# A change to a kernel

A Trainium2 kernel in Tile for eight cores. Each change is traced through the code before it is run; then its result is given, and at the end why.

## The inputs

From the reference program:

~~~python
kernel_name = 'mk_seq_preln_d1_jaxref_r8_99ad74'
_drawn_inputs = setup_float32
def setup_float32(seed: int=0):
    np.random.seed(seed)
    _w = jnp.asarray
    def _L0_attn_setup():
        import jax, jax.numpy as jnp
        import numpy as np
        import math
        HIDDEN = 512
        NUM_HEADS = 32
        HEAD_DIM = HIDDEN // NUM_HEADS
        SCALE = 1.0 / HEAD_DIM
        def _alibi_slopes(n_heads: int) -> np.ndarray:
            cp2 = 2 ** math.floor(math.log2(n_heads))
            base = 2 ** (-2 ** (-(math.log2(cp2) - 3)))
            slopes = base ** np.arange(1, cp2 + 1, dtype=np.float32)
            if cp2 != n_heads:
                extra_base = 2 ** (-2 ** (-(math.log2(2 * cp2) - 3)))
                n_rem = min(cp2, n_heads - cp2)
                extra = extra_base ** np.arange(1, 1 + 2 * n_rem, 2, dtype=np.float32)
                slopes = np.concatenate([slopes, extra])
            return slopes.astype(np.float32)
        key = jax.random.key(0)
        k1, k2, k3, k4, k5 = jax.random.split(key, 5)
        B, S = (2, 256)
        return {'hidden_states': jax.random.normal(k1, (B, S, HIDDEN), dtype=jnp.float32), 'w_attn': jax.random.normal(k2, (HIDDEN, 3 * HIDDEN), dtype=jnp.float32) * 0.02, 'b_attn': jnp.zeros((3 * HIDDEN,), dtype=jnp.float32), 'w_proj': jax.random.normal(k3, (HIDDEN, HIDDEN), dtype=jnp.float32) * 0.02, 'b_proj': jnp.zeros((HIDDEN,), dtype=jnp.float32)}
    _L0_attn_in = _L0_attn_setup()
    def _L0_ffn_setup():
        import jax, jax.numpy as jnp
        import numpy as np
        HIDDEN = 512
        INTER = 1376
        key = jax.random.key(0)
        k0, k1, k2, k3 = jax.random.split(key, 4)
        scale_h = 1.0 / np.sqrt(HIDDEN)
        scale_i = 1.0 / np.sqrt(INTER)
        return {'x': jax.random.normal(k0, (4, 32, HIDDEN), dtype=jnp.float32), 'w_gate': jax.random.normal(k1, (INTER, HIDDEN), dtype=jnp.float32) * scale_h, 'w_up': jax.random.normal(k2, (INTER, HIDDEN), dtype=jnp.float32) * scale_h, 'w_down': jax.random.normal(k3, (HIDDEN, INTER), dtype=jnp.float32) * scale_i}
    _L0_ffn_in = _L0_ffn_setup()
    _d = {'L0_attn_hidden_states': _L0_attn_in['hidden_states'], 'L0_attn_w_attn': _L0_attn_in['w_attn'], 'L0_attn_b_attn': _L0_attn_in['b_attn'], 'L0_attn_w_proj': _L0_attn_in['w_proj'], 'L0_attn_b_proj': _L0_attn_in['b_proj'], 'L0_ffn_w_gate': _L0_ffn_in['w_gate'], 'L0_ffn_w_up': _L0_ffn_in['w_up'], 'L0_ffn_w_down': _L0_ffn_in['w_down']}
    _x0 = _d['L0_attn_hidden_states']
    _d['L0_attn_hidden_states'] = jax.random.normal(jax.random.fold_in(jax.random.key(0), 1), (4, 512, 512), dtype=_x0.dtype)
    del _x0
    return _d
def setup_float32(seed=0):
    import zlib
    import numpy as np
    out = dict(_drawn_inputs(seed))
    spreads = {'L0_attn_b_attn': (0.0, 0.1), 'L0_attn_b_proj': (0.0, 0.1)}
    factors = {}
    for name, (base, spread) in spreads.items():
        noise = np.random.default_rng([zlib.crc32(name.encode()), seed]).standard_normal(out[name].shape)
        drawn = base * np.exp(spread * noise) if base else spread * noise
        out[name] = jnp.asarray(drawn.astype(out[name].dtype))
    for name, factor in factors.items():
        out[name] = (out[name] * factor).astype(out[name].dtype)
    return out
def setup_inputs():
    return {k: jnp.asarray(v).astype(jnp.bfloat16) for k, v in setup_float32(0).items()}
~~~

## The kernel

This version passes the check below.

~~~python
import numpy as np
import ml_dtypes
import concourse.bass as bass
import concourse.tile as tile
from concourse import mybir
from concourse.kernels.custom_comms.operand import get_peer_info
from concourse.libnrt import PhysicalAddress, logical_to_physical_core_id
F32 = mybir.dt.float32
BF16 = mybir.dt.bfloat16
ACT = mybir.ActivationFunctionType
ALU = mybir.AluOpType
PSUM = bass.MemoryType.PSUM
ENG = mybir.EngineType
S, H, NH, HD, P = 512, 512, 32, 16, 128
NL = 16
NIT = 11
VC = 17
LIMIT = 15.0
WIDE = range(6, 20)
EPS = 1e-5
GROUP = [list(range(8))]
UNITS = (
    (("full", 0, 0), ("last", 0, 1), ("full", 1, 0)),
    (("full", 0, 0), ("full", 0, 1), ("full", 0, 2), ("last", 0, 3), ("full", 1, 2), ("full", 1, 0), ("full", 1, 1)),
)
def input_shard_spec():
    batch = ("core_a", "core_b")
    return {
        "L0_attn_hidden_states": (batch, None, None),
        "L0_ffn_w_gate": (None, batch),
        "L0_ffn_w_up": (None, batch),
        "L0_ffn_w_down": (batch, None),
    }
def _slopes():
    return ((2.0 ** (-0.25)) ** np.arange(1, NH + 1, dtype=np.float64)).reshape(2, 1, NL)
def _decay_table():
    sl = _slopes()
    p = np.arange(P).reshape(1, P, 1)
    lift = np.maximum(0.0, 127.0 * sl - 43.0)
    tab = np.ones((2, P, 6, NL))
    tab[1, :32, 5, :] = 0.0
    tab[:, :, 0, :] = np.exp(sl * (p - 127) + lift)
    for d in range(1, 4):
        tab[:, :, d, :] = np.exp(-128.0 * d * sl)
    tab[:, :, 4, :] = sl
    return tab.astype(np.float32)
def _rel_table():
    q = np.arange(S).reshape(S, 1)
    k = np.arange(S).reshape(1, S)
    rel = np.where(k <= q, (k - q).astype(np.float64), -1e30)
    return rel.reshape(4, P, S).astype(np.float32)
def _code_tables():
    lam = 64.0
    p = np.arange(P)
    bits = np.stack([(p >> b) & 1 for b in range(7)]).astype(np.float64)
    kc = np.zeros((16, P))
    kc[0:7], kc[7:14], kc[14] = bits, 1.0 - bits, 1.0
    qc = lam * kc
    qc[14] = -7.0 * lam
    rows = np.arange(P)
    k_out = np.zeros((P, 2, 4, P))
    q_out = np.zeros((P, 2, 2, 4, P))
    for r in rows:
        k_out[r] = kc[r % 16]
        q_out[r, :, (r // 16) % 2, :, :] = qc[r % 16]
    return k_out.astype(ml_dtypes.bfloat16), q_out.astype(ml_dtypes.bfloat16)
def _head_blocks():
    m = np.zeros((P, 8), dtype=np.float32)
    for p in range(P):
        m[p, p // 16] = 1.0 / 16.0
    return m.astype(ml_dtypes.bfloat16)
def _head_masks():
    m = np.zeros((P, 2), dtype=np.float32)
    for p in range(P):
        m[p, (p // 16) % 2] = 1.0 / 16.0
    return m
def vidx(d, kt):
    return (0, 4, 7, 9)[d] + kt
def peer(arm, rank):
    dst = PhysicalAddress.from_phys(
        logical_to_physical_core_id(arm.logical - arm.logical % 8 + rank, 0), node_id=arm.pa.node_id
    )
    info = get_peer_info(arm.pa, dst)
    return {"pid": info.peer_pid, "routing_id": info.peer_routing_id, "dma_engine_mask": info.peer_dma_mask}
def lanes(arm, rank):
    return bin(peer(arm, rank)["dma_engine_mask"]).count("1")
def kernel(tc, ins, outs):
    nc = tc.nc
    out = outs[0]
    x = ins["L0_attn_hidden_states"]
    w_attn, b_attn = ins["L0_attn_w_attn"], ins["L0_attn_b_attn"]
    w_proj, b_proj = ins["L0_attn_w_proj"], ins["L0_attn_b_proj"]
    w_gate, w_up, w_down = ins["L0_ffn_w_gate"], ins["L0_ffn_w_up"], ins["L0_ffn_w_down"]
    ident_d = nc.inline_tensor(np.eye(P, dtype=np.float32).astype(ml_dtypes.bfloat16), name="identc")
    hm_d = nc.inline_tensor(_head_masks(), name="hmc")
    decay_d = nc.inline_tensor(_decay_table(), name="decayc")
    blk_d = nc.inline_tensor(_head_blocks(), name="blkc")
    rel_d = nc.inline_tensor(_rel_table(), name="relc")
    kcode, qcode = _code_tables()
    kcode_d = nc.inline_tensor(kcode, name="kcodec")
    qcode_d = nc.inline_tensor(qcode, name="qcodec")
    with (
        tc.tile_pool(name="const", bufs=1) as cp,
        tc.tile_pool(name="work", bufs=2) as wp,
        tc.tile_pool(name="prob", bufs=20) as pp,
        tc.tile_pool(name="psc", bufs=2, space=PSUM) as psc,
        tc.tile_pool(name="psa", bufs=2, space=PSUM) as psa,
        tc.tile_pool(name="psv", bufs=2, space=PSUM) as psv,
    ):
        xt = cp.tile([P, 4, H], BF16, name="xt")
        xv = x[0].rearrange("(t p) h -> t p h", p=P)
        for t in range(4):
            (nc.sync if t % 2 == 0 else nc.scalar).dma_start(out=xt[:, t, :], in_=xv[t])
        ident = cp.tile([P, P], BF16, name="ident")
        nc.scalar.dma_start(out=ident[:], in_=ident_d[:])
        mhalf = cp.tile([P, 2], F32, name="mhalf")
        nc.vector.memset(mhalf[:], -0.5)
        scr = cp.tile([P, 2], F32, name="scr")
        nc.scalar.activation(out=scr[:], in_=mhalf[:], func=ACT.Exp)
        par = nc.sync.snap(nc.sync.partition_id() % 2)
        wq = cp.tile([P, 4, 3, 2 * P], BF16, name="wq")
        wq_v = w_attn.rearrange("(k p) (j two c) -> two p k j c", p=P, j=3, two=2)
        wg_n = cp.tile([P, 6, P], BF16, name="wg_n")
        wu_n = cp.tile([P, 6, P], BF16, name="wu_n")
        wd_n = cp.tile([P, 768], BF16, name="wd_n")
        brow = cp.tile([1, 6, P], BF16, name="brow")
        wtab = cp.tile([P, 6, NL], F32, name="wtab")
        nc.sync.dma_start(
            out=brow[0:1, 0:2, :],
            in_=b_attn[0:H].rearrange("(two i c) -> two i c", two=2, i=2)[bass.ds(par, 1)],
        )
        for j in (0, 1):
            nc.sync.dma_start(out=wq[:, :, j, :], in_=wq_v[bass.ds(par, 1), :, :, j, :].squeeze(0))
        nc.scalar.dma_start(
            out=brow[0:1, 2:6, :].rearrange("p (i h) c -> p i h c", i=2),
            in_=b_attn[2 * H : 3 * H].rearrange("(h i c) -> i h c", h=2, i=2).unsqueeze(0),
        )
        hm = cp.tile([P, 2], F32, name="hm")
        nc.scalar.dma_start(out=hm[:], in_=hm_d[:])
        nc.sync.dma_start(out=wtab[:], in_=decay_d[bass.ds(par, 1)].squeeze(0))
        nc.sync.dma_start(out=wg_n[:], in_=w_gate[bass.ds(par * 608, 768), :].rearrange("(m p) h -> p m h", p=P))
        nc.sync.dma_start(out=wu_n[:], in_=w_up[bass.ds(par * 608, 768), :].rearrange("(m p) h -> p m h", p=P))
        nc.sync.dma_start(out=wq[:, :, 2, :], in_=wq_v[bass.ds(par, 1), :, :, 2, :].squeeze(0))
        nc.sync.dma_start(out=wd_n[:], in_=w_down[:, bass.ds(par * 608, 768)])
        xres = cp.tile([P, 2, H], BF16, name="xres")
        nc.sync.dma_start(
            out=xres[:], in_=x[0].rearrange("(c two p) h -> two p c h", two=2, p=P)[bass.ds(par, 1)].squeeze(0)
        )
        wpj = cp.tile([P, 4, H], BF16, name="wpj")
        nc.sync.dma_start(out=wpj[:], in_=w_proj.rearrange("(k p) h -> p k h", p=P))
        bpb = cp.tile([P, H], BF16, name="bpb")
        nc.sync.dma_start(out=bpb[:], in_=b_proj[:].unsqueeze(0).to_broadcast([P, H]))
        xb = cp.tile([P, 2, H], F32, name="xb")
        km = cp.tile([P, 2, 4, S], BF16, name="km")
        warm = cp.tile([P, 512], BF16, name="warm")
        nc.vector.memset(warm[:], 0.0)
        nc.gpsimd.memset(km[:, 1].bitcast(F32), 0.0)
        one = cp.tile([1, P], BF16, name="one")
        nc.vector.memset(one[:], 1.0)
        nc.vector.memset(km[:, 0].bitcast(F32), 0.0)
        vp = cp.tile([P, 10, NL, VC], BF16, name="vp")
        blk = cp.tile([P, 8], BF16, name="blk")
        nc.sync.dma_start(out=blk[:], in_=blk_d[:])
        wall = [cp.tile([P, 8, 768], BF16, name=f"wall{j}") for j in range(3)]
        xatt = [cp.tile([P, 2, 2, P], BF16, name=f"xatt{c}") for c in range(2)]
        yall = [cp.tile([P, 8, H], BF16, name="yall0")] + [cp.tile([P, 8, H // 2], BF16, name=f"yall1{h}") for h in range(2)]
        att = [cp.tile([P, 2, 2, P], BF16, name=f"att{c}") for c in range(2)]
        for t in yall[1:]:
            nc.gpsimd.memset(t[:].bitcast(F32), 0.0)
        def stoke(n):
            wu = psa.tile([P, 512], F32, name="wu", tag="acc")
            for _ in range(n):
                nc.tensor.matmul(wu[:], lhsT=warm[:, 0:P], rhs=warm[:], start=True, stop=True)
        xnT = cp.tile([P, 4, S], BF16, name="xnT")
        xst = cp.tile([P, 4, 2, 6], F32, name="xst")
        xmv = cp.tile([P, 4, 2], F32, name="xmv")
        xrs = cp.tile([P, 4], F32, name="xrs")
        def stats_x(tt, hf):
            cols = slice(256 * hf, 256 * hf + 256)
            nc.vector.bn_stats(out=xst[:, tt, hf, :], in_=xt[:, tt, cols])
        def aggr_x(tt):
            nc.vector.bn_aggr(out=xmv[:, tt, :], in_=xst[:, tt])
        def eps_x(t0, t1):
            nc.vector.tensor_scalar_add(out=xrs[:, t0:t1], in0=xmv[:, t0:t1, 1], scalar1=EPS)
        def rstd_x(t0, t1):
            nc.gpsimd.tensor_tensor(out=xrs[:, t0:t1], in0=xrs[:, t0:t1], in1=mhalf[:, 0 : t1 - t0], op=ALU.pow)
        xn_of = {}
        def norm_x(tt):
            xn = wp.tile([P, H], BF16, name="xn", tag="xn", bufs=4)
            nc.vector.tensor_scalar(
                out=xn[:], in0=xt[:, tt, :], scalar1=xmv[:, tt, 0:1], scalar2=xrs[:, tt : tt + 1], op0=ALU.subtract,
                op1=ALU.mult,
            )
            xn_of[tt] = xn
        def transpose_x(tts, pool, tag):
            pt = pool.tile([P, len(tts), 4, P], BF16, name="pt", tag=tag)
            for n, tt in enumerate(tts):
                for k in range(4):
                    nc.tensor.transpose(pt[:, n, k, :], xn_of[tt][:, k * P : (k + 1) * P], ident[:])
            return pt
        def transpose_copy(tts, pt, put):
            put(
                out=xnT[:, :, tts[0] * P : (tts[-1] + 1) * P].rearrange("p k (t q) -> p t k q", q=P),
                in_=pt[:],
            )
        qm = cp.tile([P, 2, 2, S], BF16, name="qm")
        kT = cp.tile([P, 2, S], BF16, name="kT")
        peak = cp.tile([P, 2, 2, 2], F32, name="peak")
        def spread(i, u, eng):
            toks = slice(256 * u, 256 * u + 256)
            for g in range(4):
                rows = slice(32 * g, 32 * g + 32)
                eng.tensor_copy(out=km[rows, i, g, toks], in_=kT[rows, i, toks])
        bcol = cp.tile([P, 8], F32, name="bcol")
        def bias_columns():
            pb = psa.tile([P, 6], F32, name="pbc", tag="acc")
            for n in range(6):
                nc.tensor.matmul(pb[:, n : n + 1], lhsT=brow[0:1, n, :], rhs=one[:, 0:1], start=True, stop=True)
            nc.scalar.copy(out=bcol[:, 0:6], in_=pb[:])
            nc.scalar.activation(out=bcol[:, 6:8], in_=pb[:, 0:2], func=ACT.Abs)
        acc = {}
        def proj(j, u, i):
            dst = acc[j, u, i] = (psv, psa)[j].tile([P, 256], F32, name="pqk", tag=("pv", "acc")[j])
            toks = slice(256 * u, 256 * u + 256)
            for k in range(4):
                nc.tensor.matmul(
                    dst[:], lhsT=wq[:, k, j, i * P : (i + 1) * P], rhs=xnT[:, k, toks], start=k == 0, stop=k == 3
                )
        def k_store(u, i):
            nc.scalar.copy(out=kT[:, i, 256 * u : 256 * u + 256], in_=acc[1, u, i][:])
        def q_store(u, i):
            pq = acc[0, u, i]
            nc.vector.scalar_tensor_tensor(
                out=qm[:, i, :, 256 * u : 256 * u + 256],
                in0=pq[:].unsqueeze(1).to_broadcast([P, 2, 256]),
                scalar=bcol[:, i : i + 1],
                in1=hm[:].unsqueeze(2).to_broadcast([P, 2, 256]),
                op0=ALU.add,
                op1=ALU.mult,
            )
        qb = cp.tile([P, 2, 2], F32, name="qb")
        def q_store_scalar(u, i):
            for h in range(2):
                nc.scalar.activation(
                    out=qm[:, i, h, 256 * u : 256 * u + 256], in_=acc[0, u, i][:], func=ACT.Identity,
                    bias=qb[:, i, h : h + 1], scale=hm[:, h : h + 1],
                )
        def q_peak(u, i):
            nc.vector.tensor_reduce(
                out=peak[:, u, 0, i : i + 1], in_=acc[0, u, i][:], axis=mybir.AxisListType.X, op=ALU.max,
                apply_absolute_value=True,
            )
        def k_peak(u, i):
            nc.vector.tensor_reduce(
                out=peak[:, u, 1, i : i + 1], in_=acc[1, u, i][:], axis=mybir.AxisListType.X, op=ALU.max,
                apply_absolute_value=True,
            )
        def k_peak_stored(u):
            nc.vector.tensor_reduce(
                out=peak[:, u, 1, :], in_=kT[:, :, 256 * u : 256 * u + 256], axis=mybir.AxisListType.X, op=ALU.max,
                apply_absolute_value=True,
            )
        prod = cp.tile([P, 2, 2], BF16, name="prod")
        def bound_products():
            top = cp.tile([P, 2], F32, name="top")
            nc.vector.tensor_tensor(
                out=peak[:, :, 0, :], in0=peak[:, :, 0, :], in1=bcol[:, 6:8].unsqueeze(1).to_broadcast([P, 2, 2]),
                op=ALU.add,
            )
            nc.vector.tensor_tensor(out=top[:], in0=peak[:, 0, 1, :], in1=peak[:, 1, 1, :], op=ALU.max)
            nc.vector.tensor_tensor(
                out=prod[:], in0=peak[:, :, 0, :], in1=top[:].unsqueeze(1).to_broadcast([P, 2, 2]), op=ALU.mult
            )
        def bound_flag():
            okf = cp.tile([1, 33], F32, name="okf")
            oki = cp.tile([1, 1], mybir.dt.int32, name="oki")
            pb = psv.tile([1, 32], F32, name="pb", tag="pv")
            for n in range(4):
                nc.tensor.matmul(
                    pb[:, 8 * n : 8 * n + 8], lhsT=prod[:, n // 2, n % 2 : n % 2 + 1], rhs=blk[:], start=True, stop=True
                )
            nc.vector.tensor_scalar(
                out=okf[:, 0:32], in0=pb[:], scalar1=LIMIT, scalar2=1.0, op0=ALU.is_le, op1=ALU.min, accum_out=okf[:, 32:33]
            )
            nc.vector.tensor_copy(out=oki[:], in_=okf[:, 32:33])
            return oki
        def v_proj(kt, pool, tag):
            pv = pool.tile([P, 2 * P], F32, name="pvp", tag=tag)
            for k in range(4):
                nc.tensor.matmul(
                    pv[:], lhsT=xnT[:, k, kt * P : (kt + 1) * P], rhs=wq[:, k, 2, :], start=k == 0, stop=k == 3
                )
            return pv
        def v_store(kt, pv):
            nc.vector.tensor_tensor(
                out=vp[:, vidx(0, kt), :, 0:16],
                in0=pv[:].rearrange("p (h d) -> p h d", h=NL),
                in1=wtab[:, 0, :].unsqueeze(2).to_broadcast([P, NL, 16]),
                op=ALU.mult,
            )
        def v_scale(d, kt):
            nc.gpsimd.tensor_tensor(
                out=vp[:, vidx(d, kt), :, :],
                in0=vp[:, vidx(0, kt), :, :],
                in1=wtab[:, d, :].unsqueeze(2).to_broadcast([P, NL, VC]),
                op=ALU.mult,
            )
        mine = [cp.tile([P, 768], BF16, name=f"mine{j}") for j in range(3)]
        def weight_prep(j, pool, tag):
            src = (wg_n, wu_n, wd_n)[j]
            pt = pool.tile([P, 6, P], BF16, name="wt", tag=tag)
            for m in range(6):
                blk = src[:, m, :] if j < 2 else src[:, m * P : (m + 1) * P]
                nc.tensor.transpose(pt[:, m, :], blk, ident[:])
            return pt
        def weight_copy(j, pt):
            lo = 0
            if j == 2:
                lo = 1
                nc.vector.tensor_scalar(
                    out=mine[2][:, 0:P], in0=pt[:, 0, :], scalar1=wtab[:, 5, 0:1], scalar2=None, op0=ALU.mult
                )
            nc.vector.tensor_copy(out=mine[j][:, lo * P :], in_=pt[:, lo:, :].rearrange("p m q -> p (m q)"))
        def weight_send(cc, j):
            dst, sem = wall[j], cc.sems[(0, 1, 15)[j]]
            inc = cc.remote_dma_broadcast_einops(
                dst[:], mine[j][:], remote_sem=sem, repeat="R p f -> S p R f", local_sem=cc.sems[(8, 9, 16)[j]]
            )
            cc.wait_inc(sem, inc, acquire=[dst[:]])
        def scores(c, kind, i, kt, gp, wide):
            sc = psc.tile([P, 2, 512], F32, name="sc", tag="sc")
            parts = [(i, 2 * c, 2, 0)] if kind == "full" else [(0, kt, 1, 0), (1, kt, 1, 256)]
            for ii, t, n, o in parts:
                for g in range(2):
                    rg = 2 * gp + g
                    cols = slice(kt * P, (kt + 1) * P)
                    rows = slice(0, P) if wide else slice(32 * rg, 32 * rg + 32)
                    nc.tensor.matmul(
                        sc[:, g, o : o + 256 * n],
                        lhsT=km[:, ii, rg, cols] if wide else kT[rows, ii, cols],
                        rhs=qm[rows, ii, :, t * P : (t + n) * P],
                        start=True,
                        stop=True,
                    )
            return sc
        def prob(c, kind, i, kt, gp, sc):
            pt = pp.tile([P, 2, 2, 2, P], BF16, name="pt", tag="pt")
            nc.scalar.activation(out=pt[:].rearrange("p g t h q -> p (g t h q)"), in_=sc[:].rearrange("p g f -> p (g f)"), func=ACT.Exp)
            if kt >= 2 * c:
                dg = pt[:].rearrange("p g h t q -> p (g h) t q")[:, :, 0, :] if kind == "full" else pt[:].rearrange("p g i h q -> p (g i h) q")
                nc.gpsimd.affine_select(
                    out=dg, in_=dg, pattern=[[0, dg.shape[1]], [1, P]], compare_op=ALU.is_ge, fill=0.0, base=0,
                    channel_multiplier=-1,
                )
            return pt
        pvt = {}
        seen = {}
        def attend(c, kind, i, kt, gp, pt):
            total = (2 * c + 1) * 16 + 8
            parts = [(i, 2 * c, 0), (i, 2 * c + 1, 1)] if kind == "full" else [(0, kt, 0), (1, kt, 1)]
            for ii, t, s in parts:
                if (c, ii) not in pvt:
                    pvt[c, ii] = psv.tile([P, 2, 8, VC], F32, name="pv", tag="pv")
                    seen[c, ii] = 0
                for g in range(2):
                    for hh in range(2):
                        h = 2 * (2 * gp + g) + hh
                        n = seen[c, ii] = seen[c, ii] + 1
                        nc.tensor.matmul(
                            pvt[c, ii][:, t - 2 * c, h, :],
                            lhsT=pt[:, g, hh, s, :] if kind == "full" else pt[:, g, s, hh, :],
                            rhs=vp[:, vidx(t - kt, kt), 8 * ii + h, :],
                            start=n == 1,
                            stop=n == total,
                        )
                if seen[c, ii] == total and c == 1:
                    normalize(c, ii, pvt[c, ii])
        def normalize(c, i, pv):
            rd = wp.tile([P, 2, 8], F32, name="rd", tag="rd")
            nc.vector.reciprocal(out=rd[:], in_=pv[:, :, :, 16])
            nc.vector.tensor_tensor(
                out=att[c][:, :, i, :].rearrange("p t (h d) -> p t h d", d=HD),
                in0=pv[:, :, :, 0:HD],
                in1=rd[:].unsqueeze(3).to_broadcast([P, 2, 8, HD]),
                op=ALU.mult,
            )
        def exchange(cc, c, parts, sem, local):
            n = 0
            for arm in tc.SwitchCoreId([ENG.Pool], n=128):
                r = arm.logical % 8
                pr = r % 2
                to = peer(arm, r ^ 1)
                n = 0
                for i in parts:
                    cc.remote_dma(xatt[c][:, pr, i, :], att[c][:, 1 - pr, i, :], remote_sem=sem, local_sem=local, **to)
                    n += lanes(arm, r ^ 1)
                for i in parts:
                    nc.gpsimd.tensor_copy(out=xatt[c][:, pr, i, :], in_=att[c][:, pr, i, :])
                cc.wait_inc(
                    local, n, acquire_for_writing=[att[c][:, 1 - pr, i, :] for i in parts], block_collective=True
                )
            cc.wait_inc(sem, n, acquire=[xatt[c][:, h, i, :] for h in range(2) for i in parts])
        sent = {}
        def send_out(cc, piece, y, sem, rows, cols, queues):
            sent[piece] = y
            dst = yall[piece]
            src_v = dst[:].rearrange("p (b two) h -> two p b h", two=2)
            dst_v = out[:, rows, cols].rearrange("b (two p) h -> two p b h", two=2)
            def store():
                for two in range(2):
                    queues[two].dma_start(out=dst_v[two], in_=src_v[two])
            for arm in tc.SwitchCoreId([ENG.Pool] + ([ENG.SP] if piece == 0 else []), n=128):
                r = arm.logical % 8
                if piece == 0:
                    cc.remote_dma(dst[:, r, :], y[:], remote_sem=sem, **peer(arm, 0))
                else:
                    cc.remote_dma(dst[:, r, :], y[:], remote_sem=sem, local_sem=cc.sems[12 + piece], **peer(arm, 0))
                if r == 0:
                    tot = 0
                    for s in range(8):
                        pa = PhysicalAddress.from_phys(
                            logical_to_physical_core_id(arm.logical + s, 0), node_id=arm.pa.node_id
                        )
                        tot += bin(get_peer_info(pa, arm.pa).peer_dma_mask).count("1")
                    cc.wait_inc(sem, tot, acquire=[dst[:]])
                    if piece == 0:
                        store()
                if piece == 2:
                    for p in (1, 2):
                        cc.wait_inc(
                            cc.sems[12 + p], lanes(arm, 0), acquire_for_writing=[sent[p][:]], block_collective=True
                        )
            if piece > 0:
                store()
        late, hold = [], []
        def flush(n=100):
            while late and n:
                late.pop(0)()
                n -= 1
        vcopy, scopy = nc.vector.tensor_copy, nc.scalar.copy
        def layer_norm(po_parts):
            n = len(po_parts)
            st = wp.tile([P, n, 6], F32, name="st", tag=f"stb{n}")
            mv = wp.tile([P, 2], F32, name="mv", tag="mvb")
            rs = wp.tile([P, 1], F32, name="rs", tag="rsb")
            for hf, po in enumerate(po_parts):
                nc.vector.bn_stats(out=st[:, hf, :], in_=po)
            nc.vector.bn_aggr(out=mv[:], in_=st[:])
            nc.vector.tensor_scalar_add(out=rs[:], in0=mv[:, 1:2], scalar1=EPS)
            return mv, rs
        def rsqrt(rs):
            nc.gpsimd.tensor_tensor(out=rs[:], in0=rs[:], in1=mhalf[:, 0:1], op=ALU.pow)
        def xn_part(xn, x1, mv, rs, cols):
            nc.vector.tensor_scalar(
                out=xn[:, cols], in0=x1[:, cols], scalar1=mv[:, 0:1], scalar2=rs[:, 0:1], op0=ALU.subtract, op1=ALU.mult
            )
        def post_first(cc):
            c = 0
            po = psa.tile([P, 512], F32, name="po", tag="acc")
            attnT = wp.tile([P, 4, P], BF16, name="attnT", tag="attnT")
            pt = psa.tile([P, 4, P], BF16, name="ptp", tag="acc")
            for i in range(2):
                for h in range(2):
                    nc.tensor.transpose(pt[:, 2 * i + h, :], xatt[c][:, h, i, :], ident[:])
            nc.vector.tensor_tensor(
                out=attnT[:], in0=pt[:], in1=bcol[:, 2:6].unsqueeze(2).to_broadcast([P, 4, P]), op=ALU.add
            )
            yield
            for n in range(4):
                i, h = divmod(n, 2)
                nc.tensor.matmul(po[:], lhsT=attnT[:, n, :], rhs=wpj[:, 2 * h + i, :], start=n == 0, stop=n == 3)
                if n == 1:
                    yield
            xn = wp.tile([P, H], BF16, name="xn2", tag="xn2")
            x1 = wp.tile([P, H], F32, name="x1", tag="x1")
            nc.vector.tensor_tensor(out=x1[:], in0=po[:], in1=xb[:, 0, :], op=ALU.add)
            mv, rs = layer_norm([x1[:]])
            yield
            rsqrt(rs)
            yield
            xn_part(xn, x1, mv, rs, slice(0, H))
            yield
            pt = psa.tile([P, 4, P], BF16, name="pt2", tag="acc")
            x2T = wp.tile([P, 4, P], BF16, name="x2T", tag="x2T")
            for k in range(4):
                nc.tensor.transpose(pt[:, k, :], xn[:, k * P : (k + 1) * P], ident[:])
            nc.vector.tensor_copy(out=x2T[:], in_=pt[:])
            yield
            yield from ffn(cc, 0, x1, x2T)
        def post_last(cc):
            c = 1
            half = [slice(0, 256), slice(256, 512)]
            attnT = wp.tile([P, 4, P], BF16, name="attnT", tag="attnT")
            for i in range(2):
                pt = psc.tile([P, 2, P], BF16, name="ptp", tag="sc")
                for h in range(2):
                    nc.tensor.transpose(pt[:, h, :], xatt[c][:, h, i, :], ident[:])
                nc.vector.tensor_tensor(
                    out=attnT[:, 2 * i : 2 * i + 2, :], in0=pt[:],
                    in1=bcol[:, 2 + 2 * i : 4 + 2 * i].unsqueeze(2).to_broadcast([P, 2, P]), op=ALU.add,
                )
                yield
                if i == 0:
                    po = [psv.tile([P, 256], F32, name="po", tag="pv") for _ in half]
                for p, cols in zip(po, half):
                    for h in range(2):
                        nc.tensor.matmul(
                            p[:], lhsT=attnT[:, 2 * i + h, :], rhs=wpj[:, 2 * h + i, cols],
                            start=i == 0 and h == 0, stop=i == 1 and h == 1,
                        )
                if i == 0:
                    yield
            xh = wp.tile([P, H], BF16, name="xh", tag="xh")
            xn = wp.tile([P, H], BF16, name="xn2", tag="xn2")
            x1 = wp.tile([P, H], F32, name="x1", tag="x1")
            for p, cols in zip(po, half):
                nc.vector.tensor_tensor(out=x1[:, cols], in0=p[:], in1=xb[:, 1, cols], op=ALU.add)
            for cols in half:
                nc.scalar.copy(out=xh[:, cols], in_=x1[:, cols])
            mv, rs = layer_norm([x1[:, cols] for cols in half])
            rsqrt(rs)
            yield
            x2T = wp.tile([P, 4, P], BF16, name="x2T", tag="x2T")
            for hf, cols in enumerate(half):
                xn_part(xn, xh, mv, rs, cols)
            yield
            for hf, cols in enumerate(half):
                pt = psv.tile([P, 2, P], BF16, name="pt2", tag="pv")
                for k in range(2):
                    nc.tensor.transpose(pt[:, k, :], xn[:, (2 * hf + k) * P : (2 * hf + k + 1) * P], ident[:])
                (vcopy, scopy)[1 - hf](out=x2T[:, 2 * hf : 2 * hf + 2, :], in_=pt[:])
            yield
            yield from ffn(cc, 1, x1, x2T)
        def ffn(cc, c, x1, x2T):
            hT = wp.tile([P, NIT, P], BF16, name="hT", tag="hT")
            ncol = 1 if c == 0 else 2
            w, js = H // ncol, 4 // ncol
            pds = {}
            def down(hcol, it):
                if it == 0:
                    pds[hcol] = psc.tile([P, js, P], F32, name="pd", tag="sc")
                pd = pds[hcol]
                half, m = (0, it) if it < 5 else (1, it - 5)
                nc.tensor.matmul(
                    pd[:],
                    lhsT=hT[:, it, :],
                    rhs=wall[2][:].rearrange("p (j two) f -> p j two f", two=2)[
                        :, js * hcol : js * hcol + js, half, m * P : m * P + P
                    ],
                    start=it == 0,
                    stop=it == NIT - 1,
                )
                if it == NIT - 1:
                    y = wp.tile([P, w], BF16, name="y", tag=f"y{c}")
                    nc.vector.scalar_tensor_tensor(
                        out=y[:], in0=pd[:].rearrange("p j q -> p (j q)"), scalar=0.5, in1=x1[:, hcol * w : hcol * w + w],
                        op0=ALU.mult, op1=ALU.add,
                    )
                    piece = c + hcol
                    send_out(
                        cc, piece, y, cc.sems[5 + piece], slice(2 * c * P, (2 * c + 2) * P),
                        slice(hcol * w, hcol * w + w), [nc.sync, nc.scalar if piece == 2 else nc.sync],
                    )
            b0 = 0
            for nb in (2, 2, 2, 2, 2, 1) if c == 0 else (2, 2, 2, 2, 1, 1, 1):
                if c == 1 and b0 in (4, 6, 10):
                    pg = psv.tile([P, 2, 2, P], F32, name="pgs", tag="pv")
                else:
                    pg = psa.tile([P, 2, 2, P], F32, name="pg", tag="acc")
                th = wp.tile([P, 4, P], F32, name="th", tag="th", bufs=4)
                def gate_part(pg=pg, th=th, b0=b0, nb=nb):
                    nc.vector.scalar_tensor_tensor(
                        out=th[:, 0:nb, :], in0=th[:, 0:nb, :], scalar=1.0, in1=pg[:, 0, 0:nb, :], op0=ALU.add, op1=ALU.mult
                    )
                def up_part(pg=pg, th=th, b0=b0, nb=nb):
                    nc.vector.tensor_tensor(
                        out=hT[:, b0 : b0 + nb, :], in0=th[:, 0:nb, :], in1=pg[:, 1, 0:nb, :], op=ALU.mult
                    )
                for j in range(2):
                    for b in range(nb):
                        it = b0 + b
                        half, m = (0, it) if it < 5 else (1, it - 5)
                        for k in range(4):
                            o = m * P
                            nc.tensor.matmul(
                                pg[:, j, b, :],
                                lhsT=wall[j][:, 2 * k + half, o : o + P],
                                rhs=x2T[:, k, :],
                                start=k == 0,
                                stop=k == 3,
                            )
                        if b == nb - 1 and j == 1:
                            nc.scalar.activation(out=th[:, 0:nb, :], in_=pg[:, 0, 0:nb, :], func=ACT.Tanh, scale=0.5)
                            late.extend([gate_part, up_part])
                            if c == 1 or not hold:
                                flush()
                        yield
                b0 += nb
                if c == 0 and b0 == 10:
                    for it in range(6):
                        down(0, it)
                        yield
            if c == 0:
                for it in range(6, NIT):
                    down(0, it)
                    yield
            else:
                for hcol, it in (
                    [(0, it) for it in range(8)]
                    + [(1, it) for it in range(3)]
                    + [(0, it) for it in range(8, NIT)]
                    + [(1, it) for it in range(3, NIT)]
                ):
                    down(hcol, it)
        def pump(gen, n):
            for _ in range(n):
                if next(gen, "end") == "end":
                    return
        todo = [(c, *un, gp) for c in range(2) for un in UNITS[c] for gp in range(2)]
        made, raw = [], []
        done = [0]
        def sc(n=1):
            for _ in range(n):
                raw.append(scores(*todo[len(raw)], len(raw) in WIDE))
        def ex(n=1):
            for _ in range(n):
                made.append(prob(*todo[len(made)], raw[len(made)]))
        def at(n=1):
            for _ in range(n):
                attend(*todo[done[0]], made[done[0]])
                done[0] += 1
        def exact():
            vraw = cp.tile([P, 4, NL, HD], BF16, name="vraw")
            slow = cp.tile([P, 4, NL, VC], BF16, name="slow")
            rw = cp.tile([P, NL], F32, name="rw")
            rel = cp.tile([P, S], F32, name="rel")
            sb = cp.tile([P, S], F32, name="sb")
            pr = cp.tile([P, S], BF16, name="pr")
            prT = cp.tile([P, 4, P], BF16, name="prT")
            qs = cp.tile([P, P], BF16, name="qs")
            ks = cp.tile([P, S], BF16, name="ks")
            vs = cp.tile([P, 4, HD], BF16, name="vs")
            tiny = cp.tile([P, 4], F32, name="tiny")
            nc.vector.memset(slow[:], 1.0)
            for kt in (2, 3):
                pv = psc.tile([P, 2 * P], F32, name="xv", tag="sc")
                for k in range(4):
                    nc.tensor.matmul(
                        pv[:], lhsT=xnT[:, k, kt * P : (kt + 1) * P], rhs=wq[:, k, 2, :], start=k == 0, stop=k == 3
                    )
                nc.vector.tensor_copy(out=vraw[:, kt], in_=pv[:].rearrange("p (h d) -> p h d", d=HD))
            for kt in range(2):
                nc.vector.reciprocal(out=rw[:], in_=vp[:, vidx(0, kt), :, 16])
                nc.vector.tensor_tensor(
                    out=vraw[:, kt], in0=vp[:, vidx(0, kt), :, 0:HD], in1=rw[:].unsqueeze(2).to_broadcast([P, NL, HD]),
                    op=ALU.mult,
                )
            for i in range(2):
                for u in range(2):
                    spread(i, u, nc.vector)
            with tc.For_i(0, 4) as t:
                nc.sync.dma_start(out=rel[:], in_=rel_d[bass.ds(t, 1)].squeeze(0))
                with tc.For_i(0, 2) as i, tc.For_i(0, 4) as g, tc.For_i(0, 2) as hh:
                    one = [bass.ds(i, 1), bass.ds(g, 1), bass.ds(hh, 1)]
                    nc.vector.tensor_copy(
                        out=qs[:],
                        in_=qm[:].rearrange("p i h (t q) -> p i h t q", q=P)[:, one[0], one[2], bass.ds(t, 1), :]
                        .squeeze(3).squeeze(2).squeeze(1),
                    )
                    nc.vector.tensor_copy(out=ks[:], in_=km[:, one[0], one[1], :].squeeze(2).squeeze(1))
                    nc.vector.tensor_copy(
                        out=vs[:],
                        in_=vraw[:].rearrange("p k (i g h) d -> p i g h k d", i=2, h=2)[:, one[0], one[1], one[2]]
                        .squeeze(3).squeeze(2).squeeze(1),
                    )
                    nc.vector.tensor_copy(
                        out=tiny[:, 3:4],
                        in_=wtab[:, 4, :].rearrange("p (i g h) -> p i g h", i=2, h=2)[:, one[0], one[1], one[2]]
                        .squeeze(3).squeeze(2),
                    )
                    ps = psc.tile([P, S], F32, name="xs", tag="sc")
                    nc.tensor.matmul(ps[:], lhsT=qs[:], rhs=ks[:], start=True, stop=True)
                    nc.vector.scalar_tensor_tensor(
                        out=sb[:], in0=rel[:], scalar=tiny[:, 3:4], in1=ps[:], op0=ALU.mult, op1=ALU.add
                    )
                    nc.vector.tensor_reduce(
                        out=tiny[:, 0:1], in_=sb[:], axis=mybir.AxisListType.X, op=ALU.max, negate=True
                    )
                    nc.scalar.activation(
                        out=pr[:], in_=sb[:], func=ACT.Exp, bias=tiny[:, 0:1], accum_out=tiny[:, 1:2]
                    )
                    px = psc.tile([P, 4, P], BF16, name="px", tag="sc")
                    for kt in range(4):
                        nc.tensor.transpose(px[:, kt, :], pr[:, kt * P : (kt + 1) * P], ident[:])
                    nc.vector.tensor_copy(out=prT[:], in_=px[:])
                    po = psc.tile([P, HD], F32, name="xo", tag="sc")
                    for kt in range(4):
                        nc.tensor.matmul(
                            po[:], lhsT=prT[:, kt, :], rhs=vs[:, kt, :], start=kt == 0, stop=kt == 3
                        )
                    nc.vector.reciprocal(out=tiny[:, 2:3], in_=tiny[:, 1:2])
                    nc.vector.tensor_scalar(
                        out=slow[:].rearrange("p t (i g h) d -> p t i g h d", i=2, h=2)[
                            :, bass.ds(t, 1), one[0], one[1], one[2], 0:HD
                        ].squeeze(4).squeeze(3).squeeze(2).squeeze(1),
                        in0=po[:], scalar1=tiny[:, 2:3], scalar2=None, op0=ALU.mult,
                    )
            nc.sync.dma_start(out=kT[:].rearrange("p i (t k) -> p i t k", t=4), in_=kcode_d[:])
            nc.sync.dma_start(out=qm[:].rearrange("p i h (t q) -> p i h t q", q=P), in_=qcode_d[:])
            for u in range(2):
                spread(0, u, nc.vector)
            nc.vector.memset(vp[:, 4:10], 0.0)
            nc.vector.memset(wtab[:, 1:4, :], 0.0)
            nc.vector.memset(wtab[:, 0, :], 1.0)
            nc.vector.memset(xnT[:, :, 256:512], 0.0)
            for kt in (2, 3):
                nc.vector.tensor_copy(out=xnT[:, kt - 2, kt * P : (kt + 1) * P], in_=ident[:])
                nc.vector.tensor_copy(
                    out=wq[:, kt - 2, 2, :].rearrange("p (h d) -> p h d", d=HD), in_=slow[:, kt, :, 0:HD]
                )
            nc.vector.tensor_copy(out=vp[:, 0:4], in_=slow[:])
            for i in range(2):
                nc.vector.tensor_copy(out=pvt[0, i][:], in_=slow[:, 0:2, 8 * i : 8 * i + 8, :])
            for (c, kind, i, kt, gp), pt in list(zip(todo, made))[done[0] :]:
                nc.vector.memset(pt[:], 0.0)
                if kt >= 2 * c:
                    for s in range(1 if kind == "full" else 2):
                        for g in range(2):
                            nc.vector.tensor_copy(
                                out=pt[:, g, :, s, :] if kind == "full" else pt[:, g, s], in_=ident[:].unsqueeze(1).to_broadcast([P, 2, P])
                            )
        with tc.collective(
            replica_groups=GROUP,
            shared_outs=[t[:] for t in wall] + [xatt[0][:], xatt[1][:]] + [t[:] for t in yall],
            sems=17,
        ) as cc:
            with tc.manual_schedule(engines={ENG.PE, ENG.Activation, ENG.DVE, ENG.Pool}):
                stats_x(0, 0)
                stats_x(0, 1)
                stats_x(1, 0)
                aggr_x(0)
                stats_x(1, 1)
                eps_x(0, 1)
                rstd_x(0, 1)
                aggr_x(1)
                eps_x(1, 2)
                rstd_x(1, 2)
                norm_x(0)
                norm_x(1)
                stats_x(2, 0)
                stoke(10)
                p0 = transpose_x([0], psc, "sc")
                p1 = transpose_x([1], psc, "sc")
                transpose_copy([0], p0, scopy)
                transpose_copy([1], p1, vcopy)
                stats_x(2, 1)
                stats_x(3, 0)
                stats_x(3, 1)
                aggr_x(2)
                aggr_x(3)
                eps_x(2, 4)
                rstd_x(2, 4)
                nc.gpsimd.tensor_copy(
                    out=vp[:, 0:4, :, 16], in_=wtab[:, 0, :].unsqueeze(1).to_broadcast([P, 4, NL])
                )
                bias_columns()
                for h in range(2):
                    nc.gpsimd.tensor_tensor(
                        out=qb[:, :, h], in0=bcol[:, 0:2], in1=hm[:, h : h + 1].to_broadcast([P, 2]), op=ALU.mult
                    )
                proj(0, 0, 0)
                proj(1, 0, 0)
                k_store(0, 0)
                spread(0, 0, nc.gpsimd)
                q_store(0, 0)
                proj(1, 0, 1)
                proj(0, 0, 1)
                k_store(0, 1)
                norm_x(2)
                norm_x(3)
                sc(2)
                ex(2)
                q_peak(0, 0)
                p2 = transpose_x([2, 3], psa, "acc")
                transpose_copy([2, 3], p2, vcopy)
                q_store(0, 1)
                wt = weight_prep(0, psa, "acc")
                pv0 = v_proj(0, psv, "pv")
                v_store(0, pv0)
                weight_copy(0, wt)
                weight_send(cc, 0)
                v_scale(1, 0)
                proj(1, 1, 0)
                k_store(1, 0)
                sc(2)
                ex(2)
                q_peak(0, 1)
                proj(0, 1, 0)
                proj(1, 1, 1)
                q_store(1, 0)
                k_store(1, 1)
                q_peak(1, 0)
                proj(0, 1, 1)
                q_store_scalar(1, 1)
                k_peak_stored(0)
                k_peak(1, 1)
                v_scale(2, 0)
                pv1 = v_proj(1, psa, "acc")
                sc(2)
                ex(2)
                at(2)
                q_peak(1, 1)
                nc.vector.tensor_reduce(
                    out=peak[:, 1, 1, 0:1], in_=kT[:, 0, 256:512], axis=mybir.AxisListType.X, op=ALU.max,
                    apply_absolute_value=True,
                )
                bound_products()
                v_store(1, pv1)
                wts = [weight_prep(1, psa, "acc")]
                oki = bound_flag()
                v_scale(3, 0)
                sc()
                ex()
                at(2)
                wts.append(weight_prep(2, psa, "acc"))
                at(2)
                sc()
                ex()
                sc()
                ex()
                safe = nc.values_load(oki[0:1, 0:1], min_val=0, max_val=1)
                with tc.If(safe == 0):
                    exact()
                for i in range(2):
                    normalize(0, i, pvt[0, i])
                exchange(cc, 0, [0, 1], cc.sems[2], cc.sems[10])
                weight_copy(1, wts[0])
                weight_send(cc, 1)
                first, last = post_first(cc), post_last(cc)
                weight_copy(2, wts[1])
                spread(0, 1, nc.vector)
                weight_send(cc, 2)
                for d, kt in ((1, 1), (2, 1)):
                    v_scale(d, kt)
                nc.gpsimd.tensor_tensor(out=xb[:, 0, :], in0=xres[:, 0, :], in1=bpb[:], op=ALU.add)
                pv2 = v_proj(2, psv, "pv")
                v_store(2, pv2)
                at()
                sc()
                ex()
                pv3 = v_proj(3, psa, "acc")
                v_store(3, pv3)
                pump(first, 1)
                spread(1, 1, nc.vector)
                at()
                sc()
                ex()
                pump(first, 1)
                v_scale(1, 2)
                at()
                sc()
                ex()
                pump(first, 1)
                at()
                sc()
                pump(first, 1)
                ex()
                at()
                sc()
                ex()
                spread(1, 0, nc.vector)
                pump(first, 1)
                at()
                sc()
                ex()
                sc()
                ex()
                pump(first, 1)
                at()
                sc()
                ex()
                pump(first, 1)
                at()
                assert done[0] == 14
                exchange(cc, 1, [0], cc.sems[3], cc.sems[11])
                nc.gpsimd.tensor_tensor(out=xb[:, 1, :], in0=xres[:, 1, :], in1=bpb[:], op=ALU.add)
                for n in (2, 1, 1):
                    sc()
                    ex()
                    pump(first, n)
                    at()
                hold.append(1)
                pump(first, 1)
                at()
                pump(first, 1)
                at()
                at()
                exchange(cc, 1, [1], cc.sems[4], cc.sems[12])
                for j in range(3):
                    cc.wait_inc(
                        cc.sems[(8, 9, 16)[j]], nc.gpsimd.remote_dma_broadcast_local_sem_inc,
                        acquire_for_writing=[mine[j][:]], block_collective=True,
                    )
                pump(last, 1)
                flush()
                pump(first, 5)
                pump(last, 1)
                flush()
                pump(first, 2)
                pump(last, 1)
                flush()
                pump(first, 2)
                pump(last, 1)
                flush(2)
                pump(first, 10)
                pump(last, 1)
                flush(2)
                pump(last, 1)
                pump(first, 2)
                flush()
                hold.clear()
                pump(first, 4)
                pump(last, 1)
                pump(first, 1000)
                pump(last, 1000)
~~~

## The check

Each version is built for the chip and then run in the instruction-level simulator with its race detector on. The run must end, and the outputs must be finite and agree with the reference within bounds. A version can fail by a data race, a semaphore race, a deadlock, NaN or inf, wrong values, a read of memory that it has not written, or a refusal by the build. The simulator fills memory that was never written with NaN and refuses most reads of bytes that still belong to an earlier tile. Tile gives a tile its slot at its first write; tiles of one tag take their slots in the order in which the code first writes them, while other ready work may be reordered; a deadlock over slots is found when the kernel is built.

## Change 1, to the kernel above

~~~diff
--- before.py
+++ after.py
@@ -180,6 +180,21 @@
             nc.vector.bn_stats(out=xst[:, tt, hf, :], in_=xt[:, tt, cols])
         def aggr_x(tt):
             nc.vector.bn_aggr(out=xmv[:, tt, :], in_=xst[:, tt])
+        sums = cp.tile([P, 2, 2], F32, name="sums")
+        msq = cp.tile([P, 2], F32, name="msq")
+        junk = cp.tile([P, H], BF16, name="junk")
+        def sums_x(tt):
+            for n, func in enumerate((ACT.Identity, ACT.Square)):
+                nc.scalar.activation(out=junk[:], in_=xt[:, tt, :], func=func, accum_out=sums[:, n, tt - 2 : tt - 1])
+        def var_x():
+            mean = xmv[:, 2:4, 0]
+            nc.gpsimd.tensor_scalar(out=mean, in0=sums[:, 0, :], scalar1=1.0 / H, scalar2=None, op0=ALU.mult)
+            nc.gpsimd.tensor_scalar(
+                out=xrs[:, 2:4], in0=sums[:, 1, :], scalar1=1.0 / H, scalar2=EPS, op0=ALU.mult, op1=ALU.add
+            )
+            nc.gpsimd.tensor_tensor(out=msq[:], in0=mean, in1=mean, op=ALU.mult)
+            nc.gpsimd.tensor_tensor(out=xrs[:, 2:4], in0=xrs[:, 2:4], in1=msq[:], op=ALU.subtract)
+            nc.gpsimd.tensor_scalar(out=xrs[:, 2:4], in0=xrs[:, 2:4], scalar1=EPS, scalar2=None, op0=ALU.max)
         def eps_x(t0, t1):
             nc.vector.tensor_scalar_add(out=xrs[:, t0:t1], in0=xmv[:, t0:t1, 1], scalar1=EPS)
         def rstd_x(t0, t1):
@@ -220,7 +235,8 @@
             nc.scalar.activation(out=bcol[:, 6:8], in_=pb[:, 0:2], func=ACT.Abs)
         acc = {}
         def proj(j, u, i):
-            dst = acc[j, u, i] = (psv, psa)[j].tile([P, 256], F32, name="pqk", tag=("pv", "acc")[j])
+            n = 1 - j if (u, i) == (1, 1) else j
+            dst = acc[j, u, i] = (psv, psa)[n].tile([P, 256], F32, name="pqk", tag=("pv", "acc")[n])
             toks = slice(256 * u, 256 * u + 256)
             for k in range(4):
                 nc.tensor.matmul(
@@ -238,13 +254,6 @@
                 op0=ALU.add,
                 op1=ALU.mult,
             )
-        qb = cp.tile([P, 2, 2], F32, name="qb")
-        def q_store_scalar(u, i):
-            for h in range(2):
-                nc.scalar.activation(
-                    out=qm[:, i, h, 256 * u : 256 * u + 256], in_=acc[0, u, i][:], func=ACT.Identity,
-                    bias=qb[:, i, h : h + 1], scale=hm[:, h : h + 1],
-                )
         def q_peak(u, i):
             nc.vector.tensor_reduce(
                 out=peak[:, u, 0, i : i + 1], in_=acc[0, u, i][:], axis=mybir.AxisListType.X, op=ALU.max,
@@ -735,6 +744,8 @@
             sems=17,
         ) as cc:
             with tc.manual_schedule(engines={ENG.PE, ENG.Activation, ENG.DVE, ENG.Pool}):
+                sums_x(2)
+                sums_x(3)
                 stats_x(0, 0)
                 stats_x(0, 1)
                 stats_x(1, 0)
@@ -747,36 +758,26 @@
                 rstd_x(1, 2)
                 norm_x(0)
                 norm_x(1)
-                stats_x(2, 0)
                 stoke(10)
                 p0 = transpose_x([0], psc, "sc")
                 p1 = transpose_x([1], psc, "sc")
                 transpose_copy([0], p0, scopy)
                 transpose_copy([1], p1, vcopy)
-                stats_x(2, 1)
-                stats_x(3, 0)
-                stats_x(3, 1)
-                aggr_x(2)
-                aggr_x(3)
-                eps_x(2, 4)
+                var_x()
                 rstd_x(2, 4)
                 nc.gpsimd.tensor_copy(
                     out=vp[:, 0:4, :, 16], in_=wtab[:, 0, :].unsqueeze(1).to_broadcast([P, 4, NL])
                 )
                 bias_columns()
-                for h in range(2):
-                    nc.gpsimd.tensor_tensor(
-                        out=qb[:, :, h], in0=bcol[:, 0:2], in1=hm[:, h : h + 1].to_broadcast([P, 2]), op=ALU.mult
-                    )
                 proj(0, 0, 0)
                 proj(1, 0, 0)
                 k_store(0, 0)
                 spread(0, 0, nc.gpsimd)
+                norm_x(2)
                 q_store(0, 0)
                 proj(1, 0, 1)
                 proj(0, 0, 1)
                 k_store(0, 1)
-                norm_x(2)
                 norm_x(3)
                 sc(2)
                 ex(2)
@@ -801,7 +802,6 @@
                 k_store(1, 1)
                 q_peak(1, 0)
                 proj(0, 1, 1)
-                q_store_scalar(1, 1)
                 k_peak_stored(0)
                 k_peak(1, 1)
                 v_scale(2, 0)
@@ -816,13 +816,13 @@
                 )
                 bound_products()
                 v_store(1, pv1)
-                wts = [weight_prep(1, psa, "acc")]
                 oki = bound_flag()
+                q_store(1, 1)
                 v_scale(3, 0)
                 sc()
                 ex()
                 at(2)
-                wts.append(weight_prep(2, psa, "acc"))
+                wts = [weight_prep(j, psa, "acc") for j in (1, 2)]
                 at(2)
                 sc()
                 ex()
~~~

### Trace

1. The hunks in order.
 - New SBUF tiles `sums` [P,2,2] F32, `msq` [P,2] F32 and `junk` [P,512] BF16, with helpers `sums_x` (ScalarE) and `var_x` (GpSimd).
 - `proj` picks its pool by `n`: for (u,i)=(1,1), Q goes to psa tag "acc" and K to psv tag "pv".
 - `qb` and `q_store_scalar` are deleted.
 - `sums_x(2)` and `sums_x(3)` head the schedule.
 - The bn_stats path for token tiles 2 and 3 becomes `var_x()`.
 - The GpSimd loop writing `qb` goes, `norm_x(2)` moves before `q_store(0,0)`, and the scalar Q store goes.
 - `q_store(1,1)` on VectorE is put after `bound_flag()`, and both `weight_prep(1)` and `weight_prep(2)` now follow the second `at(2)`.

2. Operands of `sums_x`. For tt=2 the accumulator columns are `sums[:, n, 0:1]`, for tt=3 `sums[:, n, 1:2]`, with n=0 for the sum and n=1 for the squares. So all four floats per partition are written once. Input `xt[:, tt, :]` is 512 bf16 elements loaded by DMA before the schedule, and `junk` holds 512. Is the accumulation low precision? The accumulator output is F32; the Trainium skill's activation-table page says the accumulator adds the fp32 results, so rounding to bf16 in `junk` does not enter it. Could an earlier column's sum leak into the next call? Each call has its own column, and `exact` relies on the same form (`accum_out=tiny[:, 1:2]`) as a plain row sum; the Trainium skill does not spell out the reset between instructions. A little doubt stays here.

3. Arithmetic of `var_x`. `mean` is sum/512 into `xmv[:, 2:4, 0]`. `xrs` is sumsq/512 + EPS, then minus mean squared, then floored at EPS. That is var + EPS, as `eps_x` gave from bn_aggr's column 1. `rstd_x(2,4)` raises it to -0.5 with `mhalf[:, 0:2]`, both columns written by memset. The inputs are near unit variance, so subtracting a small mean squared costs no precision. The values agree.

4. Is every byte read by `norm_x(2)` and `norm_x(3)` written? They read `xmv[:, tt, 0:1]` (GpSimd, by `mean`) and `xrs[:, tt:tt+1]` (GpSimd). `xmv[:, 2:4, 1]` and `xst[:, 2:4]` are now never written; their only readers were `eps_x(2,4)` and `aggr_x(2)`, `aggr_x(3)`, all removed. `eps_x(0,1)` and `eps_x(1,2)` read tiles 0 and 1 only. No unwritten read.

5. GpSimd legality and order. All operands of `var_x` are SBUF, so the no-PSUM rule is met. The `mean` view is a step-2 fp32 pattern with partitions from dim 0. Scalars are immediates; `scalar2=None` is the form VectorE uses in `weight_copy`. The chain on `xrs` is consecutive same-engine work, but every element stays in its own partition, hence its own Q7 core, and Tile tracks these tiles for semaphores. `mean` shares `xmv` with `aggr_x(0)`/`aggr_x(1)` on VectorE, at other elements; any ordering added points backwards in program order.

6. Can the new order at the front block? ScalarE starts with `sums_x`, waiting only for DMAs of xt[2] and xt[3]; both were issued before the schedule, xt[3] on ScalarE's own earlier queue entries. `var_x` waits for ScalarE, VectorE's `norm_x(2)` for `rstd_x(2,4)`. GpSimd before that holds `rstd_x(0,1)`, `rstd_x(1,2)`, which wait for VectorE's earlier `eps_x`. `spread(0,0,gpsimd)` is after `rstd_x(2,4)`, so it cannot hold `norm_x(2)`. `q_store(0,0)` waits behind `norm_x(2)`, and nothing before `norm_x(2)` needs it. No cycle. The `xn` tag has 4 slots for 4 tiles.

7. The "pv" slots (2). First writes in order: q000, q001, pv0, q010, k111, pvt00, pb, pvt01.
 - q010 needs pv0 gone: `v_store(0)`, ahead on VectorE and before `q_peak(0,1)`, the last reader of q001.
 - k111 needs q001 gone: `q_store(0,1)` and `q_peak(0,1)`, both ahead.
 - pvt00 at the first `at(2)` needs q010 gone: `q_store(1,0)`, `q_peak(1,0)`, ahead.
 - pb needs k111 gone: `k_store(1,1)` on ScalarE and `k_peak(1,1)` on VectorE, both before `bound_products`.
 - pvt01, first written in the second `at(2)` ("last", ii=1), needs pb gone since pvt00 is live: the `okf` instruction, which waits only for the four matmuls before it on TensorE.
 All waits point backwards.

8. The "acc" slots (2). From the middle: p2, wt0, k110, q011, pv1, wt1, wt2.
 - k110 needs p2 gone (`transpose_copy` on VectorE); q011 needs wt0 gone (`weight_copy(0)`).
 - pv1 needs k110 gone: `k_store(1,0)` on ScalarE. There is no VectorE peak on k110; its peak reads `kT`.
 - Then q011 lives until `q_store(1,1)`, after `bound_flag`. Had `weight_prep(1)` stayed before `bound_flag`, would TensorE stall on `q_store` while VectorE's `okf` waited for pb? The move settles it: TensorE's order is pv1, scores, `at(2)`, pb, scores, `at(2)`, wt1, wt2. VectorE's is `v_store(1)`, `okf`, `oki`, `q_store(1,1)`. pb precedes both preps, so `q_store(1,1)` is reached, and wt1 and wt2 get the two slots in either mapping.
 - The next acc tile is pv3 in `v_proj(3)`, after `weight_copy(1)` and `weight_copy(2)` have read wt1 and wt2, as the emission order shows. No deadlock.

9. Does anything read `qm[:, 1, :, 256:512]` before the later `q_store(1,1)`? Scores made before it are indices 0 to 5, all c=0, with columns t*128 to at most 256. Index 6 onward is c=1; units 6 to 11 before the "last" unit are ("full",0,·), i=0, using `qm[:, 0, :, 256:512]` from `q_store(1,0)`. The first c=1 use of i=1 is the "last" unit at index 12, after the If. `exact` reads all of `qm`, and it too comes after. Closed by the position of `q_store(1,1)` ahead of `values_load`.

10. Operands of the moved Q store. `q_store(1,1)` takes one PSUM tensor, `hm` from SBUF and `bcol[:, 1:2]`. It gives (q+b)*hm, while the deleted form gave q*hm + b*hm; same value. `qb` has no remaining reader. `k_store(1,1)` writes `kT[:, 1, 256:512]` as before, and `k_peak`/`q_peak` index `acc` by key, so they follow the swapped pools.

11. PSUM bank sharing: each tile has its own bank, so k111 read by ScalarE and VectorE is the same pattern as before, serialised by Tile. The list `wts` holds j=1 then j=2, matching `wts[0]` and `wts[1]`. SBUF growth is about 1 KiB, with `qb` gone. No semaphore of the collective is touched.

12. Weighing. No certain fault appears. The riskiest access is q011 holding an "acc" slot until the late `q_store(1,1)`; it is closed by both weight transposes standing after `bound_flag` and the second `at(2)`. Small doubt remains over the ScalarE accumulator semantics and GpSimd's `tensor_scalar`. The forecast is a pass.

Verdict before the run: it passes the check (chance of passing: 88 in 100).

### Result

The version passed the check.

## Why change 1 passed

A near version deadlocked:

~~~text
concourse.bass_interp.DeadlockException: Deadlock detected!
Tile pb_414 (needed by I-415, InstMatmult from kernel.py::287) is waiting for a slot of tag 'pv' of pool 'psv' (bufs=2); all of that tag's slots are held by pqk_356, pv_381.
If the tiles on a line above must be live at the same time, raise bufs= for their tag or give some of them another tag.
Core 0, ins I-416, InstMatmult from kernel.py::287 deadlocked waiting for instruction I-415, InstMatmult from kernel.py::287 to start in instruction I-416
Core 0, ins I-417, InstMatmult from kernel.py::287 deadlocked waiting for instruction I-415, InstMatmult from kernel.py::287 to start in instruction I-417
[cut]
~~~

From that version to this one:

~~~diff
--- before.py
+++ after.py
@@ -236,5 +236,6 @@
         acc = {}
         def proj(j, u, i):
-            dst = acc[j, u, i] = (psv, psa)[j].tile([P, 256], F32, name="pqk", tag=("pv", "acc")[j])
+            n = 1 - j if (u, i) == (1, 1) else j
+            dst = acc[j, u, i] = (psv, psa)[n].tile([P, 256], F32, name="pqk", tag=("pv", "acc")[n])
             toks = slice(256 * u, 256 * u + 256)
             for k in range(4):
@@ -816,5 +817,4 @@
                 bound_products()
                 v_store(1, pv1)
-                wts = [weight_prep(1, psa, "acc")]
                 oki = bound_flag()
                 q_store(1, 1)
@@ -823,5 +823,5 @@
                 ex()
                 at(2)
-                wts.append(weight_prep(2, psa, "acc"))
+                wts = [weight_prep(j, psa, "acc") for j in (1, 2)]
                 at(2)
                 sc()
~~~

The easiest place to break was `bound_flag`'s tile `pb`, in pool `psv`, tag "pv", with two slots. VectorE issues `okf`, which reads `pb`, before `q_store(1, 1)`, the store that releases Q's last projection.

In the near version `proj` used `(psv, psa)[j]`, so that projection (j=0) sat in "pv". The message says `pb_414` waits while the slots are held by `pqk_356` and `pv_381`. They are `acc[0, 1, 1]` and `pvt[0, 0]`: Q's last projection is the only one in "pv" with a reader behind `okf`, and the first `at(2)` had opened the other tile, which lives until after the If. TensorE's `pb` matmul I-415 then needed `q_store(1, 1)`, which stood on VectorE behind `okf`, which needed `pb`.

The line that keeps the order right is `n = 1 - j if (u, i) == (1, 1) else j`. Q's tile now takes "acc", and "pv" receives K's tile, whose readers `k_store(1, 1)` and `k_peak(1, 1)` stand before `bound_products`. So `pb` finds a slot free.

In "acc", the late Q tile shares two slots with `pv1`. The line `wts = [weight_prep(1, psa, "acc")]` is gone from before `bound_flag`, so neither `weight_prep(1)` nor `weight_prep(2)` stands ahead of `pb` on TensorE. Whether the swap alone would pass was not run.

The deciding rule, that a slot is free only after its tile's last reader, comes from the message and the code's order.

The trace in hindsight. The forecast was right. Step 7 decided it by listing "pv" tiles up to `pb` and naming `k_store(1,1)` and `k_peak(1,1)` as the releases; step 8 did the same for "acc". 

Step 8's question about leaving `weight_prep(1)` early was not answered for that variant: `v_store(1, pv1)` already frees one "acc" slot, and the variant was not run.

Step 2 left the accumulator's reset between instructions open, and step 12 left GpSimd's `tensor_scalar` open. The run settles both for the build and the simulator, not for the chip.

To carry over. When a PSUM tile's last reader is moved later on an engine, list that tag's tiles in first-write order and check that no instruction ahead of the moved reader on that engine needs a tile waiting for its slot.
